# A change to a kernel

A Trainium2 kernel in raw Bass. Each change is traced through the code before it is run; then its result is given, and at the end why.

## The inputs

From the reference program:

~~~python
kernel_name = 'mk_sandwich_d1_jaxref_r4_d31c33'
~~~

The reference program's inputs, by name, type and shape:

~~~text
L0_attn_x: float32 [1, 2048, 1024]
L0_attn_Wq: float32 [1024, 1024]
L0_attn_Wkv: float32 [1024, 512]
L0_attn_Wo: float32 [1024, 1024]
L0_attn_bo: float32 [1024]
L0_ffn_gate_Wq: int32 [2752, 512]
L0_ffn_up_Wq: int32 [2752, 512]
L0_ffn_down_Wq: int32 [1024, 1376]
L0_ffn_gate_scale: float32 [2752, 16]
L0_ffn_gate_zero: float32 [2752, 16]
L0_ffn_up_scale: float32 [2752, 16]
L0_ffn_up_zero: float32 [2752, 16]
L0_ffn_down_scale: float32 [1024, 43]
L0_ffn_down_zero: float32 [1024, 43]
~~~

## The kernel

This version passes the check below. Parts that the changes do not touch are left out, as marked.

~~~python
from contextlib import ExitStack
import concourse.bass as bass
from concourse import mybir
P = 128
BANK = 512
F32, F16, BF16, I32 = mybir.dt.float32, mybir.dt.float16, mybir.dt.bfloat16, mybir.dt.int32
ALU = mybir.AluOpType
ACT = mybir.ActivationFunctionType
AX = mybir.AxisListType
EPS = 1e-5
HEADS, GROUPS = 32, 8
QGROUP = 64
# ... lines 13 to 70 left out
def project_qk(nc, x, wq, wkv, ident, x_hi, x_lo, w_hi, w_lo, wv_hi, wv_lo, qk_hi, qk_lo, sem):
    T, D = x.shape
    KC = D // P
    QK = qk_hi.shape[0]
    NB, TILES, COLS = T // BANK, BANK // P, QK // P
# ... lines 76 to 89 left out
    with ExitStack() as ctx:
# ... lines 91 to 102 left out
        def of_kind(ap, kind):
            return ap.rearrange("p (g two d) -> p two g d", two=2, g=GROUPS)[:, kind]
        def columns(w, wv, i, kind):
            return (wv[:, i, :] if kind else w[:, i, D:D + VC]).rearrange("p (g d) -> p g d", g=GROUPS)
# ... lines 107 to 244 left out
def attend(nc, x_hi, x_lo, wv_hi, wv_lo, qk_hi, qk_lo, v_sb, ident, identb, causal, ones, c_hi, c_lo, sem):
    T = qk_hi.shape[1]
    D = c_hi.shape[1] * P
    HD = D // HEADS
    NT, NB, REP = T // P, T // BANK, HEADS // GROUPS
# ... lines 250 to 255 left out
    assert REP * HD == P and GROUPS % 2 == 0 and TPB == 4
    steps, last_of, first_of = [], {}, {}
    for b in range(NB):
# ... lines 259 to 263 left out
        last_of[b] = len(steps) - 1
    STEPS = len(steps)
    step_width = [sum(w for _, _, w, _ in parts) for _, parts in steps]
    TURN = STEPS - 3
# ... lines 268 to 273 left out
    early_in = [[] for _ in range(STEPS)]
    late_in = [[] for _ in range(STEPS)]
    light = [last_of[b] + d for b in range(NB - 1) for d in (3, 5)][:5]
    for s in range(TURN):
# ... lines 278 to 284 left out
        elif s in (last_of[1], last_of[2]):
# ... lines 286 to 289 left out
    units = [tile for s in range(STEPS) for tile in early_in[s] + late_in[s]]
# ... lines 291 to 293 left out
    for b in range(NB):
        first, last = first_of[b], last_of[b]
# ... lines 296 to 301 left out
    pairs = sorted({(a, c) for _, a, c, _, _ in sums if c is not None})
# ... lines 303 to 305 left out
    for n, (_, a, c, _, _) in enumerate(sums):
        freed_by[a] = n
        if c is not None:
# ... lines 309 to 317 left out
    scores_done, exp_done, pv_done = sem("c_scores_done"), sem("c_exp_done"), sem("c_pv_done")
# ... lines 319 to 323 left out
    with ExitStack() as ctx:
        sb = lambda n, s, d=F32: ctx.enter_context(nc.sbuf_tensor("c_" + n, s, d))
        ps = lambda n, s, d=F32: ctx.enter_context(nc.psum_tensor("c_" + n, s, d))
        Q, K = sb("q", [STACK + 1, 2, REP, T], F16), sb("k", [STACK + 1, 2, T], F16)
        QH, KH = sb("qh", [P, 2, T], F16), sb("kh", [P, 2, T], F16)
        PROB = sb("prob", [P, RING * REP, BANK])
        MAXES, NEGMAX = sb("maxes", [P, REP, NT, NB]), sb("negmax", [P, P])
        MROW = sb("mrow", [NT * REP, P], F16)
        C, R, CN = sb("c", [P, 2, BANK]), sb("r", [P, BANK]), sb("cn", [P, 2, BANK])
        ST, RT = sb("st", [P, BANK]), sb("rt", [P, BANK // HD])
        S1 = ps("s1", [P, REP, BANK])
# ... lines 335 to 337 left out
        def prob(g, s, lo, hi):
            slot = REP * ((STEPS * g + s) % RING)
            return PROB[:, slot:slot + REP, lo:hi]
        @block.sync
        def _(sp):
            def load_stack(g):
                buf = g % 2
                qrows, krows = slice(g * P, (g + 1) * P), slice(D + g * HD, D + (g + 1) * HD)
                for row, (qs, ks) in enumerate(((qk_hi, qk_hi), (qk_lo, qk_hi), (qk_hi, qk_lo))):
                    part = slice(row * HD, (row + 1) * HD)
                    sp.dma_start(Q[part, buf], qs[qrows, :].rearrange("(h d) t -> d h t", d=HD)
                                 ).then_inc(stack_loaded[buf], 16)
                    sp.dma_start(K[part, buf], ks[krows, :]).then_inc(stack_loaded[buf], 16)
            def load_heads(g):
                buf = g % 2
                sp.dma_start(QH[:, buf, :], qk_hi[g * P:(g + 1) * P, :]).then_inc(heads_loaded[buf], 16)
                for h in range(REP):
                    sp.dma_start(KH[h * HD:(h + 1) * HD, buf, :], qk_hi[D + g * HD:D + (g + 1) * HD, :]
                                 ).then_inc(heads_loaded[buf], 16)
            def store_maxima(g):
                sp.wait_ge(row_written, g + 1)
                sp.dma_start(Q[STACK:STACK + 1, g % 2].rearrange("o h (t q) -> o (h t) q", q=P),
                             MROW[:, :]).then_inc(max_stored, 16)
            load_heads(0)
            load_stack(0)
            load_heads(1)
            store_maxima(0)
            for g in range(GROUPS - 1):
                if g:
                    sp.wait_ge(scores_done, REP * STEPS * g)
                load_stack(g + 1)
                if g < GROUPS - 2:
                    sp.wait_ge(maxed, 2 * UNITS * (g + 1))
                    load_heads(g + 2)
                store_maxima(g + 1)
            sp.wait_ge(max_stored, 16 * GROUPS)
        @block.tensor
        def _(pe):
            def unit(g, tile):
                t, u = tile
                n, buf = number[tile], g % 2
                w = unit_width(tile)
                diag = u == t // TPB
                for half in range(2):
                    if g or n:
                        pe.wait_ge(maxed, 2 * (UNITS * g + n) - 1 + half)
                    for h in (2 * half, 2 * half + 1):
                        rows = slice(h * HD, (h + 1) * HD)
                        last = nc.tensor.matmul(S1[:, h, 0:w], QH[rows, buf, t * P:(t + 1) * P],
                                                KH[rows, buf, u * BANK:u * BANK + w], start=True, stop=not diag)
                    if diag:
                        for h in (2 * half, 2 * half + 1):
                            last = nc.tensor.matmul(S1[:, h, w - P:w], identb[:], causal[:], start=False, stop=True)
                    last.then_inc(unit_done, 1)
            def turn_maxima(g):
                pe.wait_ge(max_done, g + 1)
                nc.tensor.transpose(S1[:, 0, 0:P], NEGMAX[:, :], ident[:]).then_inc(turn_done, 1)
            def scores(g, s, heads):
                b, parts = steps[s]
                for h in heads:
                    n = REP * (STEPS * g + s) + h
                    if n >= 2:
                        pe.wait_ge(exp_done, n - 1)
                    for k, q, w, at in parts:
                        diag = k >= TPB * b
                        last = nc.tensor.matmul(S2[:, h % 2, at:at + w], K[:, g % 2, k * P:(k + 1) * P],
                                                Q[:, g % 2, h, b * BANK + q:b * BANK + q + w],
                                                start=True, stop=not diag)
                        if diag:
                            last = nc.tensor.matmul(S2[:, h % 2, at:at + P], causal[:], identb[:],
                                                    start=False, stop=True)
                    last.then_inc(scores_done, 1)
            def products(g, s):
                b, parts = steps[s]
                pe.wait_ge(exp_done, REP * (STEPS * g + s + 1))
                if s == first_of[b] and NB * g + b:
                    pe.wait_ge(ctx_read, NB * g + b)
                for k, q, w, at in parts:
                    for h in range(REP):
                        last = nc.tensor.matmul(CTX[h * HD:(h + 1) * HD, q:q + w], v_sb[:, k, g * HD:(g + 1) * HD],
                                                prob(g, s, at, at + w)[:, h, :],
                                                start=(s == first_of[b]), stop=(s == last_of[b]))
                last.then_inc(pv_done, 1)
            def sums_after(g, s):
                for n, (b, a, c, half, place) in enumerate(sums):
                    if place != s:
# ... lines 424 to 430 stand in the diff
                        last = nc.tensor.matmul(SUM[h * HD:(h + 1) * HD, half * HALF:(half + 1) * HALF], ones[:],
                                                prob(g, a, at, at + HALF)[:, h, :],
                                                start=(n == first_sum[b]), stop=(n == last_sum[b]))
                    last.then_inc(sums_done, 1)
            def half_value_tile(i, half):
                if half == 0 and i >= 2:
                    pe.wait_ge(v_done, i - 1)
                KC = x_hi.shape[1]
                for k in range(half * KC // 2, (half + 1) * KC // 2):
                    xh, xl = (x[:, k, i * P:(i + 1) * P] for x in (x_hi, x_lo))
                    o = S2[:, i % 2, 0:VC]
                    nc.tensor.matmul(o, xh, wv_hi[:, k, :], start=(k == 0), stop=False)
                    nc.tensor.matmul(o, xh, wv_lo[:, k, :], start=False, stop=False)
                    last = nc.tensor.matmul(o, xl, wv_hi[:, k, :], start=False, stop=(k == KC - 1))
                if half:
                    last.then_inc(v_product, 1)
            halves = [(i, half) for i in range(NT) for half in range(2)]
            for _ in range(2 * EARLY):
                half_value_tile(*halves.pop(0))
            pe.wait_ge(heads_loaded[0], 80)
            for tile in units:
                unit(0, tile)
                if halves:
                    half_value_tile(*halves.pop(0))
            turn_maxima(0)
            pe.wait_ge(v_done, NT)
            for g in range(GROUPS):
                more = g + 1 < GROUPS
                pe.wait_ge(stack_loaded[g % 2], 96 * (g // 2 + 1))
                pe.wait_ge(max_stored, 16 * (g + 1))
                if more:
# ... lines 462 to 471 stand in the diff
                    scores(g, s, (2, 3))
                    if more:
                        for tile in late_in[s]:
# ... lines 475 to 485 stand in the diff
            for i in range(NT):
                act.wait_ge(v_product, i + 1)
                nc.scalar.activation(v_sb[:, i, :], S2[:, i % 2, 0:VC], ACT.Copy, scale=1.0 / (XS * WS)
                                     ).then_inc(v_done, 1)
            def read_context(g, b):
                n = NB * g + b
                act.wait_ge(pv_done, STEPS * g + last_of[b] + 1)
                if n >= 2:
                    act.wait_ge(normed, n - 1)
                nc.scalar.activation(C[:, b % 2, :], CTX[:, :], ACT.Copy, scale=CS).then_inc(ctx_read, 1)
            for g in range(GROUPS):
                for s in range(STEPS):
                    w = step_width[s]
                    if s >= RING:
                        act.wait_ge(sums_done, SUMS * g + freed_by[s - RING] + 1)
                    elif g:
                        act.wait_ge(sums_done, SUMS * (g - 1) + freed_by[s - RING + STEPS] + 1)
                    for h in range(REP):
                        act.wait_ge(scores_done, REP * (STEPS * g + s) + h + 1)
# ... lines 505 to 513 stand in the diff
        def _(dve):
            def unit(g, tile):
                t, u = tile
                n = UNITS * g + number[tile]
                for half in range(2):
                    dve.wait_ge(unit_done, 2 * n + half + 1)
                    heads = slice(2 * half, 2 * half + 2)
                    nc.vector.tensor_reduce(MAXES[:, heads, t, u], S1[:, heads, 0:unit_width(tile)],
                                            AX.X, ALU.max).then_inc(maxed, 1)
            def join_maxima(g):
                dve.wait_ge(maxed, 2 * UNITS * (g + 1))
                if g:
                    dve.wait_ge(turn_done, g)
                nc.vector.tensor_reduce(NEGMAX[:, 0:NT * REP], MAXES[:].rearrange("p h t u -> p (h t) u"),
                                        AX.X, ALU.max, negate=True).then_inc(max_done, 1)
            def write_maxima(g):
                if g:
                    dve.wait_ge(max_stored, 16 * g)
                dve.wait_ge(turn_done, g + 1)
                nc.vector.tensor_scalar(MROW[:, :], S1[0:NT * REP, 0, 0:P], 1.0 / MS, None, ALU.mult
                                        ).then_inc(row_written, 1)
            def invert_piece(g, b, i):
                n = NB * g + b
                if i == 0:
                    dve.wait_ge(sums_done, SUMS * g + last_sum[b] + 1)
                    nc.vector.transpose(ST[:, :], SUM[:, :]).then_inc(sum_read, 1)
                elif i == 1:
                    dve.wait_ge(sum_read, n + 1)
                    nc.vector.reciprocal(RT[:, :], ST[:, 0:BANK:HD]).then_inc(inverted, 1)
                elif i == 2:
                    dve.wait_ge(inverted, n + 1)
                    if n:
                        dve.wait_ge(normed, n)
                    nc.vector.transpose(R[:, :], RT[:].rearrange("p (c o) -> p c o", o=1)
                                        .broadcast_to([P, BANK // HD, HD])).then_inc(spread, 1)
                else:
                    if n >= 2:
                        dve.wait_ge(ctx_lo_done, n - 1)
                    dve.wait_ge(ctx_read, n + 1)
                    dve.wait_ge(spread, n + 1)
                    nc.vector.tensor_tensor(CN[:, b % 2, :], C[:, b % 2, :], R[:], ALU.mult).then_inc(normed, 1)
            nc.vector.memset(MAXES[:], LEAST)
            nc.vector.memset(NEGMAX[:], 0.0)
            nc.vector.memset(K[STACK:STACK + 1, :, :], MS).then_inc(filled, 1)
            dve.wait_ge(filled, 1)
            for tile in units:
                unit(0, tile)
            join_maxima(0)
            write_maxima(0)
            for g in range(GROUPS):
                more = g + 1 < GROUPS
                for s in range(STEPS):
                    for b in range(NB):
                        i = s - last_of[b] - 3
                        if 0 <= i < 4:
                            invert_piece(g, b, i)
                        elif g and 0 <= i + STEPS < 4:
                            invert_piece(g - 1, b, i + STEPS)
                    if more:
                        for tile in early_in[s] + late_in[s]:
                            unit(g + 1, tile)
                        if s == TURN:
                            join_maxima(g + 1)
                            write_maxima(g + 1)
            for i in range(4):
                invert_piece(GROUPS - 1, NB - 1, i)
        @block.gpsimd
        def _(pool):
            def cut_context(g, b):
                n = NB * g + b
                at = slice(b * BANK, (b + 1) * BANK)
                pool.wait_ge(normed, n + 1)
                nc.gpsimd.tensor_copy(c_hi[:, g, at], CN[:, b % 2, :]).then_inc(ctx_hi_done, 1)
                pool.wait_ge(ctx_hi_done, n + 1)
                nc.gpsimd.tensor_tensor(c_lo[:, g, at], CN[:, b % 2, :], c_hi[:, g, at], ALU.subtract
                                        ).then_inc(ctx_lo_done, 1)
            def add(g, a, c, lo, hi, shift):
                one, two = prob(g, a, lo, hi), prob(g, c, lo + shift, hi + shift)
                return nc.gpsimd.tensor_tensor(one, one, two, ALU.add)
            def add_pair(g, a, c):
                pool.wait_ge(pv_done, STEPS * g + a + 1)
                pool.wait_ge(exp_done, REP * (STEPS * g + c + 1))
# ... lines 596 to 604 left out
            for g in range(GROUPS):
                cuts = {}
                for b in range(NB):
                    ready = last_of[b] + 6
                    if ready < STEPS:
                        cuts[min(a for a, _ in pairs if a + 2 >= ready)] = (g, b)
                    elif g:
                        cuts[min(a for a, _ in pairs if a + 2 >= ready - STEPS)] = (g - 1, b)
# ... lines 613 to 616 left out
            cut_context(GROUPS - 1, NB - 1)
def project_context(nc, c_hi, c_lo, wo, bo, x, x1_dram, ident, x2_hi, x2_lo, sem):
    KC, T = c_hi.shape[1], c_hi.shape[2]
# ... lines 620 to 756 left out
def gate_and_up(nc, x2_hi, x2_lo, quantised, ident, wd_hi, wd_lo, h_hi, h_lo, sem):
    KC, T = x2_hi.shape[1], x2_hi.shape[2]
    D = KC * P
    NB = T // BANK
# ... lines 761 to 776 left out
    with ExitStack() as ctx:
# ... lines 778 to 840 left out
        def _(sp):
# ... lines 842 to 863 left out
            def multiply(chunk, coming):
                c, n = number(chunk), height(chunk)
                for b in range(NB):
                    if coming and b < 3:
                        load(coming, b)
                    for buf, done, dram, stored in ((HH, hi_done, h_hi, hi_stored), (HL, lo_done, h_lo, lo_stored)):
                        sp.wait_ge(done, NB * c + b + 1 + (FREE if done is lo_done else 0))
# ... lines 871 to 1095 left out
def sandwich_layer(nc, x, wq, wkv, wo, bo, gate_q, up_q, down_q, gate_s, gate_z, up_s, up_z,
                   down_s, down_z, out):
    T, D = x.shape
    NT, KC = T // P, D // P
# ... lines 1100 to 1150 left out
~~~

## The check

Each version is built for the chip and then run in the instruction-level simulator with its race detector on. The run must end, and the outputs must be finite and agree with the reference within bounds. A version can fail by a data race, a semaphore race, a deadlock, NaN or inf, wrong values, a read of memory that it has not written, or a refusal by the build. The simulator fills memory that was never written with NaN and refuses most reads of bytes that still belong to an earlier tile. The race detector takes semaphore waits and drains, with what follows from them, as order. Queue order serves between TensorE's matmuls and transposes, except in the row-tile case below; on another engine it does not order a compute instruction's write after an earlier compute instruction's read, whatever the distance. It also counts as data races, when nothing orders them, two engines on one PSUM bank and 32-partition quadrant, reads included; two matmuls from different row tiles of one tiling mode into one bank and quadrant; and two Pool instructions in which different Q7 cores both read or both write the same 16 partitions, the cores being counted from each operand's start partition. A wait on an engine's compute instruction covers its earlier compute instructions. Most reads of SBUF or PSUM bytes last written under another tensor's name are refused, padding included.

## Change 1, to the kernel above

~~~diff
--- before.py
+++ after.py
@@ -424,7 +424,9 @@
                         continue
                     if n == first_sum[b] and NB * g + b:
                         pe.wait_ge(sum_read, NB * g + b)
-                    if c is not None:
+                    if c is None:
+                        pe.wait_ge(exp_done, REP * (STEPS * g + a + 1))
+                    else:
                         pe.wait_ge(added, 2 * (len(pairs) * g + pairs.index((a, c))) + half + 1)
                     at = 0 if c is None else half * HALF
                     for h in range(REP):
@@ -462,10 +464,13 @@
                     pe.wait_ge(heads_loaded[(g + 1) % 2], 80 * ((g + 1) // 2 + 1))
                 for s in range(STEPS):
                     scores(g, s, (0, 1))
-                    if s:
-                        products(g, s - 1)
+                    if s >= 2:
+                        products(g, s - 2)
                     elif g:
-                        products(g - 1, STEPS - 1)
+                        products(g - 1, STEPS + s - 2)
+                    if g:
+                        sums_after(g - 1, s + STEPS)
+                    sums_after(g, s)
                     if more:
                         for tile in early_in[s]:
                             unit(g + 1, tile)
@@ -475,11 +480,10 @@
                             unit(g + 1, tile)
                         if s == TURN:
                             turn_maxima(g + 1)
-                    if g:
-                        sums_after(g - 1, s + STEPS)
-                    sums_after(g, s)
+            products(GROUPS - 1, STEPS - 2)
+            sums_after(GROUPS - 1, STEPS)
             products(GROUPS - 1, STEPS - 1)
-            for s in range(STEPS, STEPS + 3):
+            for s in range(STEPS + 1, STEPS + 3):
                 sums_after(GROUPS - 1, s)
         @block.scalar
         def _(act):
@@ -505,9 +509,9 @@
                         nc.scalar.activation(prob(g, s, 0, w)[:, h, :], S2[:, h % 2, 0:w], ACT.Exp,
                                              scale=exp_scale).then_inc(exp_done, 1)
                     for b in range(NB - 1):
-                        if s == last_of[b] + 1:
+                        if s == last_of[b] + 2:
                             read_context(g, b)
-                    if g and s == 0:
+                    if g and s == 1:
                         read_context(g - 1, NB - 1)
             read_context(GROUPS - 1, NB - 1)
         @block.vector
~~~

### Trace

1. Hunks in order.
 - `sums_after`: a sum with `c is None` gains `pe.wait_ge(exp_done, REP * (STEPS * g + a + 1))`. It touches `SUM`, `PROB` and `exp_done`.
 - Group loop: `products` runs two steps behind the scores instead of one (`CTX`, `pv_done`, `ctx_read`). `sums_after` moves ahead of the early units and of `scores(g, s, (2, 3))`.
 - Tail: `products(STEPS-2)`, `sums_after(STEPS)`, `products(STEPS-1)`, then sums for STEPS+1 and STEPS+2.
 - Scalar: `read_context(g, b)` moves from `last_of[b] + 1` to `+ 2`, and the last block's from step 0 to step 1 of the next group (`C`, `CTX`, `ctx_read`).

2. Are all products still issued once and in order? In group 0, steps 0 and 1 issue none, step 2 issues product 0, and the last step issues STEPS-3. Group 1 step 0 issues `products(0, STEPS-2)` and step 1 issues `products(0, STEPS-1)`, from `STEPS + s - 2`. Step 2 issues `products(1, 0)`. The tail supplies the last two of group GROUPS-1. The value of `pv_done` after product (g, a) is still STEPS*g+a+1, so every numeric wait on it keeps its meaning.

3. Are the sums still complete and in the same order? Inside a step the order remains group g-1, then g. The tail calls STEPS, STEPS+1 and STEPS+2, the same three places. The relative order of sums is untouched, so the `SUMS * g + ...` thresholds hold.

4. Does the single sum (`c is None`) read `PROB` before it is written? Previously `products(g, a)` at step a+1 waited for exps through a. Now a sum placed at a+1 precedes that product. The new wait asks for REP*(STEPS*g+a+1), exactly all four heads of step a. If its place is a+1, `scores(g, a, (2, 3))` was issued in step a, so the wait can be met. A place equal to a would be unmeetable, but the old code had no exp wait through a at that point, so it would have raced there. The read is covered.

5. Can a pair sum wait for an add that needs a later product? The add waits `pv_done >= STEPS*g+a+1` and `exp_done >= REP*(STEPS*g+c+1)`. Product a is now issued at step a+2, just before `sums_after(g, a+2)`. A place of a+2 or later can be met on that side. The exp side needs c's second score pair, hence a place of at least c+1. With c = a+1 both limits are a+2. The lines that set `place` (296 to 301) are left out. The printed cut rule `a + 2 >= ready` treats a+2 as the step at which the pair's add starts, and the tail reaches STEPS+2. Both point to places at or past the limit, though the number itself is unseen.

6. Is a `PROB` slot overwritten while the delayed product reads it? Exp of step s waits `sums_done` for `freed_by[s - RING]`. For a pair, the sum needs `added`, and that needs product a. For member c and for a single step, no wait of the sum asks for the product. However, the exp also waits `scores_done` for its own step and head. Those scores are issued in step s, and the product of s-RING in step s-RING+2, earlier when RING is at least 3. The check states that a wait on an engine's compute instruction covers its earlier compute instructions, and the Trainium skill's TensorE page says matmuls complete in program order. RING's value is left out. A pair's two steps are held until a sum at a+2 or later, which makes a ring below 3 implausible. For slots carried into the next group the distance is the same.

7. Does Pool's in-place add overlap the later product? `add` writes only `prob(g, a, ...)` after `pv_done` of a; of c it reads. Product c, now later, also only reads c. Pool and TensorE reads of one SBUF slot do not conflict. Lines 596 to 604 are left out, but the `add` helper itself writes only a.

8. `CTX` handover. Take block 0 with last step L. Product L is issued at PE step L+2. Scalar reaches `read_context` after the four exps of L+2, and those need the scores of L+2 and, where the ring wait on `sums_done` applies, older sums. Product L+1, the first of block 1, is issued at PE step L+3 and waits `ctx_read`. The scores of L+3 before it wait on exps through L+2 only. The chain closes with no cycle and no overlap on the `CTX` bank. Across groups: product (g-1, STEPS-1) at step 1, the read after the exps of step 1, product (g, 0) at step 2 waiting `ctx_read >= NB*g`. The same shape closes. Had the reads stayed one step earlier, Scalar would have waited before the exps of L+2; the change moved both together.

9. `C` reuse: `act.wait_ge(normed, n - 1)` means the block two earlier is multiplied out. Vector multiplies at last+6 and waits `ctx_read >= n+1`, produced around last+2. The last block's read at step 1 precedes its multiply at step 5. Closed.

10. Can moving sums before units deadlock through Vector? `first_sum` of block b+1 waits `sum_read`, produced by `invert_piece(g, b, 0)` at Vector step last+3. Vector reaches it after the units through last+2. A first pair has a = last+1 and c = last+2, so by step 5 its place is at least last+3. All units through last+2 have then been issued by PE. At that Vector step the inversion stands before that step's units, so moving PE's sum before those units is consistent. The inversion's own need, `last_sum[b]`, is issued no later than before and precedes the next block's first sum.

11. Pool's cut in the chain: the cut waits `normed` (Vector step last+6) before an add with a+2 >= last+6. Its sum has place at least last+6. Vector needs only units through last+5, which PE has issued. The last block's cut wraps the same way. At TURN, `turn_maxima` stays after the late units in that same step, and Vector's join and write follow its units. Closed.

12. Does the ring wait stall PE? At PE step p, the first two scores require all exps of p-1, hence sums freeing p-1-RING. Sums are now issued earlier within their step, so this only loosens. The exps of step p heads 0 and 1, needed by `scores(g, p, (2, 3))`, can also use sums of place p.

13. Tail: `products(STEPS-2)` precedes sums of STEPS; `products(STEPS-1)` then precedes the remaining sums. Scalar's final `read_context` waits for all `pv_done` and has no later exp to block. PE's last sums need Pool adds whose products are already issued. The final inversion finds both inputs.

14. Weighing: counts, `CTX` ownership, slot lifetime and the Vector and Pool chains all close on the printed lines. The riskiest new access is the single sum reading `PROB` ahead of its product, closed by the added `exp_done` wait. The remaining risk is a hidden `place` too early for the delayed products, which would hang. The forecast is a pass.

Verdict before the run: it passes the check (chance of passing: 85 in 100).

### Result

The version passed the check. It also gave the right result on a Trainium2 chip.

## Why change 1 passed

A near version failed with a data race:

~~~text
RaceCondition: Single-core race (core 0)
READ(c_prob) without proper synchronization with prior op WRITE(c_prob) which is Activation instruction #1286, but this READ is only synchronized with Activation instructions through #1285.
Prior Instruction I-13619 : ACT Activation wait:S[c_scores_done]>=1151 out=[dt.float32@c_prob_set+5120:[[10240, 128], [1, 256]]] in=[dt.float32@c_s2_set:[[1024, 128], [1, 256]], 0, 0.0006905339660024879, 0] func=ActivationFunctionType.Exp  update:S[c_exp_done]++1
[cut]
~~~

From that version to this one:

~~~diff
--- before.py
+++ after.py
@@ -425,5 +425,7 @@
                     if n == first_sum[b] and NB * g + b:
                         pe.wait_ge(sum_read, NB * g + b)
-                    if c is not None:
+                    if c is None:
+                        pe.wait_ge(exp_done, REP * (STEPS * g + a + 1))
+                    else:
                         pe.wait_ge(added, 2 * (len(pairs) * g + pairs.index((a, c))) + half + 1)
                     at = 0 if c is None else half * HALF
~~~

The weakest spot is a sum with `c is None`. It reads `prob(g, a, ...)` directly, with no `added` wait to imply that the exps have run. Before the change, `products(g, a)` came ahead of it and its `exp_done` wait covered the read. Products now lag two steps, and in the tail `sums_after(GROUPS - 1, STEPS)` precedes `products(GROUPS - 1, STEPS - 1)`. The added `pe.wait_ge(exp_done, REP * (STEPS * g + a + 1))` restores the order for all four heads.

The near version lacks only that line. Its message names an Exp write gated by `c_scores_done>=1151`, so n = 1150: global step 287, head 2. The row of 10240 elements gives RING = 5. 287 % 5 = 2, so the index is 4·2 + 2 = 10 and the offset 10·512 = 5120, as printed. Before that step's head 3, `scores` waits `exp_done >= 1150`, which covers exps only through n = 1149. This matches "only synchronized ... through #1285" against #1286. The reading matmul is not named. It is likely the single sum of the last step in the tail, since 288 = 8·36 would make 287 the end of the last group. The rule, that a read of another engine's write needs waits or drains, with what follows from them, that cover the write, comes from the message and the check.

The trace in hindsight. The forecast was right. Step 4 decided it: the single sum now precedes its product, and the new wait asks for exactly four exps of step a. Steps 5 and 10 rested on the unseen lines that set `place`, with the cut rule `a + 2 >= ready` as a guess at it; the pass settles for the simulator, and the chip run agrees, that the hidden places suit the delayed products. Step 6 left RING open. The near message's row gives 5, above the 3 that step asked for. Step 7 rested partly on the omitted lines of Pool's `add_pair`. The changed `read_context` places were argued in step 8; a version with them unmoved is not run.

To carry over. When a product is delayed behind another reader of the same buffer, check whether its wait had been protecting that reader, especially in the drained tail where no later scores supply the wait.
